# A change to a kernel

A Trainium2 kernel in raw Bass. Each change is traced through the code before it is run; then its result is given, and at the end why.

## The kernel

This version passes the check below. Parts that the changes do not touch are left out, as marked.

~~~python
import concourse.bass as bass
from concourse import mybir
F32 = mybir.dt.float32
F32R = mybir.dt.float32r
U8 = mybir.dt.uint8
ALU = mybir.AluOpType
ACT = mybir.ActivationFunctionType
AX = mybir.AxisListType
P = 128
EPS = 1e-5
FLT_MAX = 3.4028234663852886e38
HI, LO = 0, 1
PRODUCTS = ((HI, HI), (LO, HI), (HI, LO))
class Unit:
    def __init__(self, q, u):
        self.q, self.u = q, u
    def plus(self, d):
        return Unit(self.q + (self.u + d) // 2, (self.u + d) % 2)
# ... lines 19 to 21 left out
    def __init__(self, nc, name, per, start=0):
        self.sem, self.per, self.start = nc.alloc_semaphore(name), per, start
    def after(self, unit, i):
        return unit.q * (2 * self.per) + (unit.u * self.per + self.start + i + 1)
    def wait(self, eng, unit, i):
        value = self.after(unit, i)
        if isinstance(value, int) and value <= self.start:
            return
        eng.wait_ge(self.sem, value)
class Tally:
    def __init__(self, nc, name, per):
        self.sem, self.per = nc.alloc_semaphore(name), per
    def wait(self, eng, block, i):
        value = block * self.per + (i + 1)
        if isinstance(value, int) and value <= 0:
            return
        eng.wait_ge(self.sem, value)
def build_block(nc, x, ctx, mask, qn_w, qn_b, cn_w, cn_b, n2_w, n2_b, q_w, kv_w, proj_w, proj_b,
                fc1_w, fc1_b, fc2_w, fc2_b, out):
    B, N, C = x.shape
    M = ctx.shape[1]
    HID = fc1_w.shape[1]
    H = 16
    D = C // H
    SCALE = D ** -0.5
    KT = C // P
    HG = P // D
    GM = HG * M
    UT = 2
    UN = UT * P
    NU = B * N // UN
    START = [min(i * P, 2 * GM - P) for i in range(-(-2 * GM // P))]
    CHUNKS = [[i for i, r in enumerate(START) if r < GM], [i for i, r in enumerate(START) if r + P > GM]]
    NEW = [CHUNKS[0], [i for i in CHUNKS[1] if i not in CHUNKS[0]]]
    NC = len(CHUNKS[0])
    NP = 2 * NC + len(NEW[1])
    assert len(CHUNKS[1]) == NC and NEW[1] == list(range(NC, len(START))) and KT == 4
    SB = 512
# ... lines 60 to 63 left out
    SETS = JT // 2
    assert B == 2 and N % UN == 0 and NU % 2 == 0 and NU >= 8 and NB >= 3 and SETS % 2 == 0 and NU == 16
# ... lines 66 to 72 left out
    fc2_v = fc2_w.rearrange("(j p) n -> j p n", p=P)
# ... lines 74 to 77 left out
    def at(name, shape, dt, offset=None):
        size = 1 if dt is U8 else 4
        for s in shape[1:]:
            size *= s
        if offset is None:
# ... lines 83 to 94 left out
    kbd = [at(f"kbd{s}", [P, B, KT, GM], F32R) for s in "hl"]
    qT = [at(f"qT{s}", [P, KT, UN], F32R) for s in "hl"]
    mask_in = at("mask_in", [P, 2, UT, M], U8)
    negm = at("negm", [P, 2, UT, M], F32)
    wp = [at(f"wp{s}", [P, KT, C], F32R) for s in "hl"]
    vbd1 = at("vbd1", [P, 2, KT * NC, P], F32R)
    S1 = at("S1", [P, UT, H * M], F32)
    PT = [at(f"PT{s}", [P, NP, UN], F32R) for s in "hl"]
    qrow = at("qrow", [1, C], F32, offset=top[0])
    aT = [at(f"aT{s}", [P, KT, UN], F32R) for s in "hl"]
# ... lines 105 to 111 left out
    vbd, S = [vbd0, vbd1], [S0, S1]
# ... lines 113 to 131 left out
    T1, T2, T4 = (at(f"T{i}", [P, 2, SB], F32) for i in (1, 2, 4))
    hring = [at(f"hring{i}", [P, C], F32) for i in range(2)]
    w1raw = at("w1raw", [P, 2, 2, 2 * P], F32)
    sums = at("sums", [P, 4, 2 * P], F32)
# ... lines 136 to 155 left out
    w2raw = at("w2raw", [P, 2, C], F32)
# ... lines 157 to 161 left out
    bank = [nc.alloc_psum_tensor(f"bank{i}", [P, 512], F32) for i in range(8)]
    bA, bS, bT, bV = bank[0:2], bank[2:4], bank[4:6], bank[6:8]
    bY, bX = bank[6:8], bank[4]
    def sem(name):
        return nc.alloc_semaphore(name)
# ... lines 167 to 170 left out
    d_x2st = sem("d_x2st")
    p_ident, p_half, p_zero, p_crs = (sem(f"p_{n}") for n in ("ident", "half", "zero", "crs"))
# ... lines 173 to 183 left out
    def count(name, per, start=0):
        return Count(nc, name, per, start)
    t_scores = count("t_scores", UT * KT)
    v_scores = count("v_scores", UT * KT, 2)
# ... lines 188 to 198 left out
    v_av = count("v_av", KT)
    t_proj = count("t_proj", UT, 1)
    v_res = count("v_res", UT, 2)
# ... lines 202 to 206 left out
    v_q = count("v_q", UT, 2)
    v_bn, v_mv, v_veps = count("v_bn", UT), count("v_mv", UT), count("v_veps", 1)
    p_rstd = count("p_rstd", 1)
    v_xhat = count("v_xhat", UT)
    p_projb = count("p_projb", UT)
    p_neg = count("p_neg", 1)
    counts1 = [v_scores, t_probT, v_probT, t_av, t_proj, v_res, t_q, v_q]
    d_w1 = [sem("d_w1_0"), sem("d_w1_1")]
    d_w2 = [sem("d_w2_0"), sem("d_w2_1")]
    d_w1st = [sem("d_w1st0"), sem("d_w1st1")]
    d_w2st = [sem("d_w2st0"), sem("d_w2st1")]
    d_w1raw, d_w2raw, d_fc2b = sem("d_w1raw"), sem("d_w2raw"), sem("d_fc2b")
    d_h = [sem("d_h0"), sem("d_h1")]
    d_acc = [sem(f"d_acc{t}") for t in range(BT)]
    d_out = [sem(f"d_out{t}") for t in range(BT)]
    def tally(name, per):
        return Tally(nc, name, per)
    p_sum, a_w1, v_w1 = tally("p_sum", 4 * SETS), tally("a_w1", 4 * SETS), tally("v_w1", 4 * SETS)
    a_w2, p_w2 = tally("a_w2", SETS), tally("p_w2", SETS)
    v_hbn, v_hmv, v_hve = tally("v_hbn", BT), tally("v_hmv", BT), tally("v_hve", BT)
    p_hrs, v_hhat, t_hT, a_raw = tally("p_hrs", BT), tally("v_hhat", BT), tally("t_hT", BT), tally("a_raw", BT)
    p_T, a_hop, v_hop = tally("p_T", 4), tally("a_hop", 7), tally("v_hop", 7)
    t_M = tally("t_M", 7 * SETS)
# ... lines 230 to 240 left out
    NORM2 = {NU - 4 - BT + t: t for t in range(BT)}
    LOOP = (0, NU - 4 - BT)
    assert LOOP[1] % 2 == 0 and NORM2[LOOP[1]] == 0
    def pipeline(eng, step):
        step(static(-3), norm=True, prep="rows")
        step(static(-2), front=True, norm=True, prep="q")
        step(static(-1), scores=True, front=True, norm=True, prep="scores")
        units(*LOOP, eng, lambda k: step(k, back=True, scores=True, front=True, norm=True))
        for n in range(LOOP[1], NU):
            step(static(n), back=True, scores=n + 1 < NU, front=n + 2 < NU, norm=n + 3 < NU,
                 norm2=NORM2.get(n), held=NORM2.get(n - 1), tail=n - (NU - 3) if n >= NU - 5 else None)
    def blocks(eng, block):
# ... lines 253 to 255 left out
        block(NB - 1, NB - 2, last=True)
    TILES = {1: (0, 1), 2: (2,), 3: (3, 4), 4: (5,), 5: (6, 7)}
    C_S4, C_S3, C_S2, C_S1, C_A11, C_A12, C_A22 = range(7)
    GROUPS = ((slice(C_A11, C_A22), w1raw[:, 0, :, :]), (slice(C_A22, 7), w1raw[:, 1, 1:2, :]),
              (slice(C_S1, C_A11), sums[:, C_S1:C_A11, :]), (slice(0, C_S1), sums[:, 0:C_S1, :]))
    FIRST, SECOND = slice(0, SB), slice(SB, TB)
    B11, B12, B21, B22 = raw[:, 0:2, FIRST], raw[:, 0:2, SECOND], raw[:, 2:4, FIRST], raw[:, 2:4, SECOND]
    T3 = B12
    HOPS = (B11, B21, T1[:, :, :], T2[:, :, :], T3, B22, T4[:, :, :])
    HOP_T = (None, None, 0, 2, 1, None, 3)
    M1, M2, M5, M6, M7, M3, M4 = range(7)
    MULS = ((C_A11, bank[0]), (C_A12, bank[1]), (C_S1, bank[2]), (C_S2, bank[3]), (C_S3, bank[5]), (C_S4, bank[0]),
            (C_A22, bank[1]))
    C11, U2, U3, U4, C12, C22, C21 = range(7)
    ADDS = ((0, M2, 1), (1, M6, 1), (2, M7, 1), (1, M5, 1), (1, M3, 1), (3, M5, 2), (2, M4, 2))
    GS = ((0, C11, 0, FIRST), (1, C12, 0, SECOND), (3, C22, 1, SECOND), (2, C21, 1, FIRST))
    def y_of(b, s, n):
        return T2[:, 0, :] if isinstance(b, int) and b == 0 and s == 0 and n == 3 else ybuf[n][:, :]
    def w2_in(s):
        return T1 if s == 0 else w2raw
    def bias2(b):
        return T2[:, 1, :] if isinstance(b, int) and b == 0 else fc2b[:, :]
    def w1_slot(s):
        return (s + 1) % 2
    def load_count(block, s):
        return (block - 1) * (16 * SETS // 2) + 16 * (s // 2 + 1)
    PLACES = []
    for odd in range(2):
        for n, i in enumerate(CHUNKS[odd]):
            for h in range(HG):
                head0, own0 = odd * GM + h * M, START[i - 1] + P if i else 0
                r0, r1 = max(head0, own0), min(head0 + M, START[i] + P)
                if r0 < r1:
                    PLACES.append((odd, n, h, r0, r1))
    def s_bank(i, prep):
        return bS[i % 2] if prep is None else (bS + bT)[i % 4]
    def slot(g_, i):
        return (g_ // 2 * len(START) + i) % NP
    def new_slots(g_):
        i, n = slot(g_, NEW[g_ % 2][0]), len(NEW[g_ % 2])
        assert i + n <= NP
        return slice(i, i + n), n
    last_unit = static(NU - 1)
    last_even = static(NU - 2)
    def key_block(part, h2, h):
        v = kbd[part][h * D:(h + 1) * D, :, 2 * h2:2 * h2 + 2, h * M:(h + 1) * M]
        return v.rearrange("p b g m -> p g b m")
    def key_psum(h2, h):
        return bank[4 + h2][h * D:(h + 1) * D, 0:2 * B * M].rearrange("p (g b m) -> p g b m", g=2, b=B)
# ... lines 305 to 307 left out
    def sync_program(sp):
# ... lines 309 to 334 left out
        for b in range(B):
            sp.wait_ge(v_vals, b + 1)
            for odd, n, h, r0, r1 in PLACES:
                chunk0, head0 = START[CHUNKS[odd][n]], odd * GM + h * M
                sp.dma_start(
                    f32(vbd[b][r0 - chunk0:r1 - chunk0, :, :, :]).rearrange(
                        "p t (a o c) n -> p (t a) o c n", o=2, c=NC)[:, :, odd, n, h * D:(h + 1) * D],
                    f32(vtok[r0 - head0:r1 - head0, b, :, :]).rearrange(
                        "p t (a o n) -> p (t a) o n", o=2, n=P)[:, :, odd, h * D:(h + 1) * D]).then_inc(d_vbd[b], 16)
        def step(k, more=True):
            v_res.wait(sp, k, UT - 1)
            sp.dma_start(x2_units[k.u][:, bass.ds(k.q, 1), :, :],
                         xr[:, bass.ds(k.slot(), 1), :, :]).then_inc(d_x2st, 16)
            if more:
                sp.wait_ge(d_x2st, k.q * 32 + (k.u * 16 + 16))
                load_x(k.plus(4))
                load_mask(k.plus(4))
        def load_h(block, t):
            t_hT.wait(sp, block, t - 2)
            sp.dma_start(hring[t % 2][:, :].unsqueeze(1),
                         x2_tiles[:, bass.ds(block, 1), t, :]).then_inc(d_h[t % 2], 16)
        def load_w1raw(s):
            if s > 0:
                v_w1.wait(sp, 0, 4 * s - 3)
                p_sum.wait(sp, 0, 4 * s - 1)
            for half in range(2):
                sp.dma_start(w1raw[:, half, :, :].rearrange("p a (k n) -> p (a k) n", n=P),
                             fc1_v[s + half * SETS]).then_inc(d_w1raw, 16)
        def load_w2raw(s):
            if s == 0:
                v_hop.wait(sp, 0, 2)
                p_T.wait(sp, 0, 2)
            elif s == 1:
                sp.wait_ge(d_x2st, 16 * NU)
            else:
                p_w2.wait(sp, 0, s - 1)
            for half in range(2):
                sp.dma_start(w2_in(s)[:, half, :], fc2_v[s + half * SETS]).then_inc(d_w2raw, 16)
        def store_w1(s):
            v_w1.wait(sp, 0, 4 * s + 3)
            sp.dma_start(w1_scr[s], f32(w1r[:, w1_slot(s), :, :, :]).rearrange("p c d n -> p (c d n)")).then_inc(
                d_w1st[w1_slot(s)], 16)
        def store_w2(s):
            p_w2.wait(sp, 0, s)
            sp.dma_start(w2_scr[s], f32(w2r[:, s % 2, :, :, :]).rearrange("p j d n -> p (j d n)")).then_inc(d_w2st[s % 2], 16)
        def load_w1(block, s):
            t_M.wait(sp, block, 7 * (s - 2) + 6)
            sp.dma_start(f32(w1r[:, w1_slot(s), :, :, :]).rearrange("p c d n -> p (c d n)"), w1_scr[s]).then_inc(
                d_w1[w1_slot(s)], 16)
# ... lines 384 to 386 left out
        def load_acc(block, t):
            sp.dma_start(acc[t][:, :].unsqueeze(1), x2_tiles[:, bass.ds(block, 1), t, :]).then_inc(d_acc[t], 16)
        def store_out(block, t):
            v_acc.wait(sp, block, BT * (SETS - 1) + t)
            sp.dma_start(out_tiles[:, bass.ds(block, 1), t, :], acc[t][:, :].unsqueeze(1)).then_inc(d_out[t], 16)
        def load_fc2b(b):
            sp.dma_start(bias2(b), fc2_b.rearrange("(a c) -> a c", a=1).to_broadcast([P, C])).then_inc(d_fc2b, 16)
        units(0, 2, sp, step)
        load_w1raw(0)
        for n in range(2, NU - 1):
            if 0 <= n - LOOP[1] + 1 < BT:
                load_h(0, n - LOOP[1] + 1)
            step(static(n), more=n + 4 < NU)
        load_w1raw(1)
        load_w2raw(0)
        v_hop.wait(sp, 0, 3)
        p_T.wait(sp, 0, 3)
        load_fc2b(0)
        store_w1(0)
        t_proj.wait(sp, last_unit, UT - 1)
        p_projb.wait(sp, last_unit, UT - 1)
        for t in range(BT):
            load_acc(0, t)
        step(last_unit, more=False)
        def block(b, before, first=False, last=False):
            for s in range(SETS):
                if first and s == 0:
                    load_w1raw(2)
                    load_w2raw(1)
                    load_fc2b(1)
                    store_w1(1)
                if not last and s == 0:
                    load_h(b + 1, 0)
                    load_h(b + 1, 1)
                if not first and s == 0:
                    for t in range(BT + 2):
                        if t < BT:
                            store_out(before, t)
                        if t >= 2:
                            sp.wait_ge(d_out[t - 2], b * 16)
                            load_acc(b, t - 2)
                    load_w1(b, 2)
                if first:
# ... lines 430 to 434 left out
                if not last:
                    for t in TILES.get(s, ()):
                        if t + 2 < BT:
                            load_h(b + 1, t + 2)
                if first:
                    if 0 < s < SETS - 1:
                        store_w1(s + 1)
# ... lines 442 to 447 left out
                elif not last:
                    load_w1(b + 1, s + 2 - SETS)
                if s == SETS - 1:
# ... lines 451 to 453 left out
                    if not last:
                        load_w2(b + 1, 0)
                elif not first:
# ... lines 457 to 462 left out
    def gpsimd_program(pool):
# ... lines 464 to 468 left out
        pool.memset(f32(kbd[LO][:, :, :, :]).rearrange("p a b c -> p (a b c)"), 0.0).then_inc(p_zkey, 1)
# ... lines 470 to 472 left out
        def may_negate(n):
            pool.wait_ge(d_mask[n.u], n.q * 16 + 16)
            v_scores.wait(pool, n.plus(-2), UT * KT - 1)
# ... lines 476 to 478 left out
        def step(k, back=False, scores=False, front=False, norm=False, prep=None,
                 norm2=None, held=None, tail=None):
            def add_projb(n, t):
                v = xr[:, bass.ds(n.slot(), 1), t, :]
                pool.tensor_tensor(v, v, projb[:, :].unsqueeze(1), ALU.add).then_inc(p_projb.sem, 1)
            def x_rstd():
                n = k.plus(3)
                v_veps.wait(pool, n, 0)
                v_xhat.wait(pool, n.plus(-1), UT - 1)
                power(rstd[:, :], veps[:, :], P).then_inc(p_rstd.sem, 1)
            def less_max(t):
                n = k.plus(1)
                v = S[n.u][:, t, :].rearrange("p (h m) -> p h m", h=H)
                return pool.tensor_tensor(v, v, nmax[:, n.u, t, :].unsqueeze(2).to_broadcast([P, H, M]), ALU.add)
            def probs(t):
                n = k.plus(1)
                v_rsum.wait(pool, n, t)
                v = S[n.u][:, t, :].rearrange("p (h m) -> p h m", h=H)
                pool.tensor_tensor(v, v, rsum[:, n.u, t, :].unsqueeze(2).to_broadcast([P, H, M]),
# ... lines 498 to 500 left out
            if prep == "rows":
                pool.wait_ge(v_cve, 1)
                power(crs[0:M, :], cve[0:M, :], M).then_inc(p_crs, 1)
                x_rstd()
                return
            if prep == "q":
                v_xhat.wait(pool, k.plus(2), UT - 1)
                zero_values(0)
                zero_values(1)
                may_negate(k.plus(2))
                negative(k.plus(2))
                x_rstd()
                return
            if prep == "scores":
                may_negate(k.plus(2))
                negative(k.plus(2))
                x_rstd()
                v_max.wait(pool, k.plus(1), 1)
# ... lines 519 to 521 left out
                pool.wait_ge(d_projb, 16)
                return
            if front:
                may_negate(k.plus(2))
            if back and tail != 2:
                add_projb(k, 0)
            if front:
                negative(k.plus(2))
            if back and tail != 2:
                add_projb(k, 1)
            if norm2 is not None:
                h_rstd(0, norm2)
            if norm:
                x_rstd()
            if tail == -2:
                w1_sums(0)
            if tail == -1:
                hop_T(0, (0, 1))
            if tail == 0:
                hop_T(0, (2, 3))
            if tail == 1:
                add_projb(last_unit, 0)
                add_projb(last_unit, 1)
            if scores:
                v_max.wait(pool, k.plus(1), 1)
                less_max(1).then_inc(p_less.sem, 1)
            if scores:
                for t in range(UT):
                    probs(t)
            if tail == 2:
# ... lines 552 to 555 left out
        def w1_sums(s):
            pool.wait_ge(d_w1raw, 32 * (s + 1))
            v_w1.wait(pool, 0, 4 * s - 1)
            a11, a12, a21, a22 = (w1raw[:, i, j:j + 1, :] for i in range(2) for j in range(2))
            pool.tensor_tensor(sums[:, C_S1:C_S1 + 1, :], a21, a22, ALU.add).then_inc(p_sum.sem, 1)
# ... lines 561 to 567 left out
        def hop_T(b, which):
            if 0 in which:
                a_raw.wait(pool, b, BT - 1)
                v_hop.wait(pool, b, -1)
                a_hop.wait(pool, b, -1)
                pool.tensor_tensor(T1[:, :, :], B12, B11, ALU.subtract).then_inc(p_T.sem, 1)
            if 1 in which:
                pool.tensor_tensor(T3, B22, B12, ALU.subtract).then_inc(p_T.sem, 1)
            if 2 in which:
                p_T.wait(pool, b, 0)
                pool.tensor_tensor(T2[:, :, :], B22, T1[:, :, :], ALU.subtract).then_inc(p_T.sem, 1)
            if 3 in which:
                p_T.wait(pool, b, 2)
                pool.tensor_tensor(T4[:, :, :], B21, T2[:, :, :], ALU.subtract).then_inc(p_T.sem, 1)
        def w2_lo(s):
            a_w2.wait(pool, 0, s)
            pool.tensor_tensor(w2r[:, s % 2, :, LO, :], w2_in(s)[:, :, :], f32(w2r[:, s % 2, :, HI, :]),
                               ALU.subtract).then_inc(p_w2.sem, 1)
        def acc_bias(b, t):
            pool.wait_ge(d_acc[t], b * 16 + 16)
            pool.tensor_tensor(acc[t][:, :], acc[t][:, :], bias2(b), ALU.add).then_inc(p_acc.sem, 1)
        pipeline(pool, step)
        def block(b, before, first=False, last=False):
            for s in range(SETS):
                if not last and s == SETS - 2:
# ... lines 593 to 597 left out
                if s == 0:
                    pool.wait_ge(d_fc2b, 16 if first else 32)
                    for t in range(BT):
                        acc_bias(b, t)
                if not last:
# ... lines 603 to 605 left out
    def scalar_program(act):
# ... lines 607 to 609 left out
        def keys_hi(h2):
# ... lines 611 to 613 left out
            for h in range(HG):
# ... lines 615 to 619 left out
        def wp_hi(k):
            if k == 0:
                act.wait_ge(d_pw, 16)
            act.activation(wp[HI][:, k, :], praw[:, k, :], ACT.Copy).then_inc(a_wp, 1)
# ... lines 624 to 638 left out
        def step(k, back=False, scores=False, front=False, norm=False, prep=None,
                 norm2=None, held=None, tail=None):
            b, s, f = k, k.plus(1), k.plus(2)
            def x_hi(t):
                t_xT.wait(act, f, t)
                t_q.wait(act, f.plus(-1), UT - 1)
                act.activation(xT[HI][:, :, t * P:(t + 1) * P], bA[t][:, :].rearrange("p (k n) -> p k n", k=KT),
                               ACT.Copy).then_inc(a_xT.sem, 1)
            def q_hi(h):
                t_q.wait(act, f, h)
                for m in (2 * h, 2 * h + 1):
                    i = act.activation(qT[HI][:, m, :], bA[h][:, (m % 2) * UN:(m % 2 + 1) * UN], ACT.Identity,
                                       bias=qbias[:, m:m + 1])
                i.then_inc(a_q.sem, 1)
            def prob_hi(g_):
                for t in range(UT):
                    i = g_ * UT + t
                    if i == 0:
                        t_av.wait(act, b.plus(-1), KT - 1)
# ... lines 658 to 664 left out
            def av_hi(g_):
                if g_ == 0:
                    t_proj.wait(act, b.plus(-1), UT - 1)
                t_av.wait(act, b, g_)
                act.activation(aT[HI][:, g_, :], bV[g_ % 2][:, 0:UN], ACT.Copy).then_inc(a_av.sem, 1)
# ... lines 670 to 702 left out
            if prep == "scores":
# ... lines 704 to 715 left out
            if tail == 1:
# ... lines 717 to 719 left out
            if tail == 2:
# ... lines 721 to 723 left out
            if scores:
                exps(0, 0, 4)
            if tail == 2:
# ... lines 727 to 729 left out
            if scores:
# ... lines 731 to 733 left out
            if tail == 1:
                w1_hi(0, 0)
                w1_hi(0, 1)
            if tail == 2:
# ... lines 738 to 741 left out
            if tail == 2:
                hop_hi(0, 4)
            if scores and prep is None:
# ... lines 745 to 748 left out
            if tail == 2:
                hop_hi(0, 5)
            if scores and prep is None:
# ... lines 752 to 754 left out
            if scores and prep is None:
# ... lines 756 to 758 left out
            if tail == 2:
# ... lines 760 to 763 left out
            if scores and prep is None:
                exps(0, 14, 16)
                exp_all(1)
            if norm2 is not None:
                h_raw(0, norm2)
            if tail == 1:
                w1_hi(0, 2)
            if tail == 2:
# ... lines 772 to 775 left out
        def w1_hi(s, i):
            place, v = GROUPS[i]
            if i == 0:
                act.wait_ge(d_w1raw, 32 * (s + 1))
                if s == 0:
                    act.wait_ge(d_x2st, 16 * (NU - 2))
                elif s == 1:
                    t_probT.wait(act, last_even, KT * UT - 1)
                    t_av.wait(act, last_even, KT - 1)
                else:
                    t_M.wait(act, 0, 7 * (s - 2) + 6)
                    act.wait_ge(d_w1st[w1_slot(s)], 16 * (s // 2))
            if i == 2:
                p_sum.wait(act, 0, 4 * s)
            if i == 3:
                p_sum.wait(act, 0, 4 * s + 3)
                if s == 0:
                    t_av.wait(act, last_even, KT - 1)
            act.activation(w1r[:, w1_slot(s), place, HI, :], v, ACT.Copy).then_inc(a_w1.sem, 1)
        def w2_hi(s):
            act.wait_ge(d_w2raw, 32 * (s + 1))
            if s >= 2:
                t_fc2.wait(act, 0, BT * (s - 1) - 1)
                act.wait_ge(d_w2st[s % 2], 16 * (s // 2))
            act.activation(w2r[:, s % 2, :, HI, :], w2_in(s)[:, :, :], ACT.Copy).then_inc(a_w2.sem, 1)
        def h_raw(b, t):
            t_hT.wait(act, b, t)
            if t == 0:
                v_hop.wait(act, b, -1)
            bank_ = bA[0] if isinstance(b, int) and b == 0 else bX
            for k in range(KT):
                i = act.activation(raw[:, k, t * P:(t + 1) * P], bank_[:, k * P:(k + 1) * P], ACT.Identity,
                                   bias=cols[:, N2B + k:N2B + k + 1], scale=cols[:, N2W + k:N2W + k + 1])
            i.then_inc(a_raw.sem, 1)
        def hop_hi(b, i):
            if i == 0:
                a_raw.wait(act, b, BT - 1)
            if HOP_T[i] is not None:
                p_T.wait(act, b, HOP_T[i])
            if isinstance(b, int) and b == 0:
# ... lines 816 to 819 left out
                if i == 6:
                    v_scores.wait(act, last_unit, UT * KT - 1)
# ... lines 822 to 828 left out
        def gelu(b, s, i):
            n, add, half, v = GS[i]
            y = y_of(b, s, n)
            v_c.wait(act, b, 7 * s + add)
            j = s + half * SETS
# ... lines 834 to 837 left out
            act.activation(gT[s % 2][:, half, HI, v], y, ACT.Copy).then_inc(a_ghi.sem, 1)
        pipeline(act, step)
        def block(b, before, first=False, last=False):
            for s in range(SETS):
                refill = not last and s == SETS - 1
                made = first and 0 < s < SETS - 1
# ... lines 844 to 856 left out
                if made:
# ... lines 858 to 865 left out
                if made:
                    w1_hi(s + 1, 2)
                    w1_hi(s + 1, 3)
                if not last:
# ... lines 870 to 872 left out
    def vector_program(dve):
        for c in counts1:
            dve.sem_inc(c.sem, c.start)
        dve.memset(f32(kbd[HI][:, :, :, :]).rearrange("p a b c -> p (a b c)"), 0.0).then_inc(v_zero, 1)
# ... lines 877 to 881 left out
        def ctx_variance():
# ... lines 883 to 887 left out
            dve.tensor_scalar(cve[0:M, :], cmv[0:M, :, 1], EPS, None, ALU.add).then_inc(v_cve, 1)
# ... lines 889 to 899 left out
        def ctxT_half():
            dve.wait_ge(t_ctxT, 1)
            for k in range(KT):
                i = dve.tensor_scalar(cxT[:, k, 0, :], bank[2][:, k * M:(k + 1) * M],
                                      cols[:, CNW + k:CNW + k + 1], cols[:, CNB + k:CNB + k + 1], ALU.mult, ALU.add)
# ... lines 905 to 912 left out
        def keys_lo(h2):
# ... lines 914 to 916 left out
            for h in range(HG):
# ... lines 918 to 923 left out
        def proj_weights(tiles):
            for k in tiles:
                dve.wait_ge(a_wp, k + 1)
                dve.tensor_tensor(wp[LO][:, k, :], praw[:, k, :], f32(wp[HI][:, k, :]), ALU.subtract).then_inc(v_wp, 1)
        def step(k, back=False, scores=False, front=False, norm=False, prep=None,
                 norm2=None, held=None, tail=None):
            b, s, f, n = k, k.plus(1), k.plus(2), k.plus(3)
            def masked(t, g_):
                i = t * KT + g_
                if i == 0:
                    p_neg.wait(dve, s, 0)
                    t_probT.wait(dve, s.plus(-2), KT * UT - 1)
                t_scores.wait(dve, s, i)
                dve.tensor_tensor(S[s.u][:, t, g_ * GM:(g_ + 1) * GM].rearrange("p (h m) -> p h m", h=HG),
                                  s_bank(i, prep)[:, 0:GM].rearrange("p (h m) -> p h m", h=HG),
                                  negm[:, s.u, t, :].unsqueeze(1).to_broadcast([P, HG, M]),
                                  ALU.add).then_inc(v_scores.sem, 1)
            def maximum(t):
                v_scores.wait(dve, s, (t + 1) * KT - 1)
                dve.tensor_reduce(nmax[:, s.u, t, :], S[s.u][:, t, :].rearrange("p (h m) -> p h m", h=H), AX.X,
                                  ALU.max, negate=True).then_inc(v_max.sem, 1)
            def x_lo(t):
                a_xT.wait(dve, f, t)
                v = slice(t * P, (t + 1) * P)
                dve.tensor_tensor(xT[LO][:, :, v], bA[t][:, :].rearrange("p (k n) -> p k n", k=KT),
                                  f32(xT[HI][:, :, v]), ALU.subtract).then_inc(v_xT.sem, 1)
            def q_lo(h):
                a_q.wait(dve, f, h)
                for m in (2 * h, 2 * h + 1):
                    i = dve.scalar_tensor_tensor(out=qT[LO][:, m, :], in0=bA[h][:, (m % 2) * UN:(m % 2 + 1) * UN],
                                                 scalar=qbias[:, m:m + 1], in1=f32(qT[HI][:, m, :]),
                                                 op0=ALU.add, op1=ALU.subtract)
                i.then_inc(v_q.sem, 1)
            def prob_lo(g_, tiles=range(UT)):
                for t in tiles:
                    i = g_ * UT + t
                    v = slice(t * P, (t + 1) * P)
# ... lines 961 to 964 left out
            def av_lo(g_):
                a_av.wait(dve, b, g_)
                dve.tensor_tensor(aT[LO][:, g_, :], bV[g_ % 2][:, 0:UN], f32(aT[HI][:, g_, :]),
                                  ALU.subtract).then_inc(v_av.sem, 1)
            def exp_sum():
                a_exp.wait(dve, s, 1)
                dve.tensor_reduce(esum[:, s.u, 1, :], S[s.u][:, 1, :].rearrange("p (h m) -> p h m", h=H), AX.X,
                                  ALU.add).then_inc(v_esum.sem, 1)
# ... lines 973 to 983 left out
            def variance():
# ... lines 985 to 987 left out
                dve.tensor_scalar(veps[:, :], mv[:, :, 1], EPS, None, ALU.add).then_inc(v_veps.sem, 1)
            def normed():
                p_rstd.wait(dve, n, 0)
                for t in range(UT):
                    t_xT.wait(dve, n.plus(-1), t)
                    dve.tensor_scalar(xhat[:, t:t + 1, :], xr[:, bass.ds(n.slot(), 1), t, :], mv[:, t, 0:1],
                                      rstd[:, t:t + 1], ALU.subtract, ALU.mult).then_inc(v_xhat.sem, 1)
            def residual(t):
                t_proj.wait(dve, b, t)
                p_projb.wait(dve, b, t)
                v = xr[:, bass.ds(b.slot(), 1), t, :]
                dve.tensor_tensor(v, bV[t][:, :].unsqueeze(1), v, ALU.add).then_inc(v_res.sem, 1)
            if prep == "rows":
                ctx_stats()
                ctx_variance()
                columns()
                stats((0,))
                ctx_normed()
                stats((1,))
                v_bn.wait(dve, n, UT - 1)
                variance()
                return
            if prep == "q":
# ... lines 1011 to 1013 left out
                n = k.plus(3)
# ... lines 1015 to 1029 left out
                n = k.plus(4)
# ... lines 1031 to 1035 left out
            if prep == "scores":
# ... lines 1037 to 1053 left out
            if scores:
# ... lines 1055 to 1059 left out
            if norm2 is not None:
                h_stats(0, norm2)
            if scores:
# ... lines 1063 to 1066 left out
            if scores and prep is None:
                maximum(0)
            if norm2 is not None:
# ... lines 1070 to 1073 left out
            if tail == 2:
                w1_lo(0, 3)
            if scores:
# ... lines 1077 to 1080 left out
            if scores:
                masked(1, 2)
            if norm and prep is None:
                stats()
                v_bn.wait(dve, n, UT - 1)
            if scores:
                masked(1, 3)
            if tail == 1:
                maximum(1)
            if tail == 2:
                hop_lo(0, 3)
            if norm and prep is None:
# ... lines 1093 to 1096 left out
            if tail == 2:
                y_add(0, 0, C11)
            if front:
                q_lo(0)
            if back:
                av_lo(1)
                prob_lo(3)
            if norm and prep is None:
                normed()
            if scores and prep is None and tail != 1:
                maximum(1)
            if norm2 is not None:
                h_normed(0, norm2)
            if back:
                av_lo(2)
            if tail == 2:
                y_add(0, 0, U2)
                hop_lo(0, 4)
            if front:
                q_lo(1)
            if back:
                av_lo(3)
            if scores and prep is None:
                recip(0)
            if scores and prep is None:
                exp_sum()
                recip(1)
            if tail == 1:
                hop_lo(0, 0)
                w1_lo(0, 0)
                hop_lo(0, 1)
            if tail == 2:
                w1_lo(1, 0)
                w1_lo(1, 1)
                hop_lo(0, 5)
            if back:
                residual(0)
            if tail == 2:
                hop_lo(0, 6)
                w1_lo(1, 2)
                w1_lo(1, 3)
            if back:
                residual(1)
            if tail == 1:
                w1_lo(0, 1)
                w1_lo(0, 2)
                hop_lo(0, 2)
        def w1_lo(s, i):
            place, v = GROUPS[i]
            a_w1.wait(dve, 0, 4 * s + i)
            dve.tensor_tensor(w1r[:, w1_slot(s), place, LO, :], v, f32(w1r[:, w1_slot(s), place, HI, :]),
                              ALU.subtract).then_inc(v_w1.sem, 1)
        def hop_lo(b, i):
            a_hop.wait(dve, b, i)
            dve.tensor_tensor(hop[i][:, LO, :, :], HOPS[i], f32(hop[i][:, HI, :, :]), ALU.subtract).then_inc(v_hop.sem, 1)
# ... lines 1152 to 1154 left out
        def h_variance(b, t):
            dve.bn_aggr(hmv[:, :], hbn[:, :]).then_inc(v_hmv.sem, 1)
            v_hmv.wait(dve, b, t)
            dve.tensor_scalar(hve[:, :], hmv[:, 1:2], EPS, None, ALU.add).then_inc(v_hve.sem, 1)
# ... lines 1159 to 1162 left out
        def y_add(b, s, i):
# ... lines 1164 to 1169 left out
            if isinstance(b, int) and b == 0 and s == 1 and i == C22:
                dve.wait_ge(d_x2st, 16 * NU)
            dve.tensor_tensor(y_of(b, s, n), MULS[m][1][:, :], y_of(b, s, other), ALU.add).then_inc(v_c.sem, 1)
        def g_lo(b, s, i):
            n, _, half, v = GS[i]
            a_ghi.wait(dve, b, 4 * s + i)
            dve.tensor_tensor(gT[s % 2][:, half, LO, v], y_of(b, s, n), f32(gT[s % 2][:, half, HI, v]),
                              ALU.subtract).then_inc(v_glo.sem, 1)
        def acc_add(b, s, t):
# ... lines 1179 to 1181 left out
            dve.tensor_tensor(acc[t][:, :], bY[t % 2][:, :], acc[t][:, :], ALU.add).then_inc(v_acc.sem, 1)
        pipeline(dve, step)
        def block(b, before, first=False, last=False):
            def add(s, t):
                if s > 0:
                    acc_add(b, s - 1, t)
                elif not first:
                    acc_add(before, SETS - 1, t)
            for s in range(SETS):
                tiles = () if last else TILES.get(s, ())
                made = first and 0 < s < SETS - 1
                if not first and s == 0:
                    hop_lo(b, 6)
                if s > 0:
                    g_lo(b, s - 1, 2)
                    g_lo(b, s - 1, 3)
                if not (first and s == 0):
                    y_add(b, s, C11)
                if not last and s == SETS - 1:
                    hop_lo(b + 1, 0)
                    y_add(b, s, U2)
                    hop_lo(b + 1, 1)
# ... lines 1204 to 1207 left out
                    hop_lo(b + 1, 2)
                    y_add(b, s, C21)
                    add(s, 0)
                    add(s, 1)
                    hop_lo(b + 1, 3)
                    add(s, 2)
                    add(s, 3)
                    add(s, 4)
                    g_lo(b, s, 0)
                    add(s, 5)
                    g_lo(b, s, 1)
                    g_lo(b, s, 2)
                    add(s, 6)
                    g_lo(b, s, 3)
                    add(s, 7)
                    hop_lo(b + 1, 4)
                    hop_lo(b + 1, 5)
                    continue
                if len(tiles) > 0:
                    h_stats(b + 1, tiles[0])
                    v_hbn.wait(dve, b + 1, tiles[0])
                if made:
                    w1_lo(s + 1, 0)
                    w1_lo(s + 1, 1)
                if not (first and s == 0):
                    y_add(b, s, U2)
                if len(tiles) > 0:
                    h_variance(b + 1, tiles[0])
                y_add(b, s, U3)
                y_add(b, s, U4)
                y_add(b, s, C12)
                y_add(b, s, C22)
                y_add(b, s, C21)
                add(s, 0)
                g_lo(b, s, 0)
                add(s, 1)
                if len(tiles) > 0:
                    h_normed(b + 1, tiles[0])
                add(s, 2)
                g_lo(b, s, 1)
                add(s, 3)
                if len(tiles) > 1:
                    h_stats(b + 1, tiles[1])
                    v_hbn.wait(dve, b + 1, tiles[1])
                add(s, 4)
                if len(tiles) > 1:
                    h_variance(b + 1, tiles[1])
                if made:
                    w1_lo(s + 1, 2)
                add(s, 5)
                if made:
                    w1_lo(s + 1, 3)
                add(s, 6)
                if len(tiles) > 1:
                    h_normed(b + 1, tiles[1])
                add(s, 7)
                if last and s == SETS - 1:
                    g_lo(b, s, 2)
                    g_lo(b, s, 3)
            if last:
                for t in range(BT):
                    acc_add(b, SETS - 1, t)
        blocks(dve, block)
    def tensor_program(pe):
        pe.wait_ge(p_ident, 2)
        def busy(n):
            for _ in range(n):
                pe.matmul(bank[6][:, 0:P], ident[:, :], ident[:, :], start=True, stop=True)
        busy(8)
        pe.wait_ge(d_rows, 16 * 7)
# ... lines 1278 to 1314 left out
                              start=(k == 0), stop=(k == KT - 1))
            i.then_inc(t_vals, 1)
        def step(k, back=False, scores=False, front=False, norm=False, prep=None,
                 norm2=None, held=None, tail=None):
            b, s, f = k, k.plus(1), k.plus(2)
            def score(t, g_):
                i = t * KT + g_
                if prep is None and i == 0:
                    v_q.wait(pe, s, UT - 1)
                if prep is not None and i in (0, 2):
# ... lines 1325 to 1332 stand in the diff
                v_q.wait(pe, f.plus(-1), t)
                if t == 0 and held is not None:
                    a_raw.wait(pe, 0, held)
                for c in range(KT):
                    mm = pe.transpose(bA[t][:, c * P:(c + 1) * P], xhat[:, t, c * P:(c + 1) * P], ident[:, :])
                mm.then_inc(t_xT.sem, 1)
            def q(m):
                if m == 0:
                    v_xT.wait(pe, f, UT - 1)
                n = 0
                for c in range(KT):
                    for w, d in PRODUCTS:
                        mm = pe.matmul(bA[m // 2][:, (m % 2) * UN:(m % 2 + 1) * UN], wq[w][:, c, m * P:(m + 1) * P],
                                       xT[d][:, c, :], start=(n == 0), stop=(n == 3 * KT - 1))
                        n += 1
                if m % 2:
                    mm.then_inc(t_q.sem, 1)
            def prob_T1(g_, t):
# ... lines 1351 to 1353 left out
                v_probT.wait(pe, b, i - 2)
                for n, c in enumerate(NEW[g_ % 2]):
                    r = g_ // 2 * 2 * GM + START[c]
                    mm = pe.transpose(bT[i % 2][:, n * P:(n + 1) * P], S[b.u][:, t, r:r + P], ident[:, :])
                mm.then_inc(t_probT.sem, 1)
            def prob_T(g_):
                for t in range(UT):
                    prob_T1(g_, t)
            def av(g_):
                if g_ == 0:
                    pe.wait_ge(d_vbd[b.u], 16 * len(PLACES))
                v_probT.wait(pe, b, g_ * UT + UT - 1)
                if g_ < 2:
                    v_res.wait(pe, b.plus(-1), g_)
                else:
                    v_av.wait(pe, b, g_ - 2)
                n = 0
                for c, i in enumerate(CHUNKS[g_ % 2]):
                    for w, d in PRODUCTS:
                        mm = pe.matmul(bV[g_ % 2][:, 0:UN], vbd[b.u][:, w, g_ * NC + c, :], PT[d][:, slot(g_, i), :],
                                       start=(n == 0), stop=(n == 3 * NC - 1))
                        n += 1
                mm.then_inc(t_av.sem, 1)
            def proj(t):
                n = 0
                for c in range(KT):
                    if t == 0 and c in (0, KT - 1):
                        v_av.wait(pe, b, KT - 2 + (c > 0))
                    for w, d in PRODUCTS:
                        mm = pe.matmul(bV[t][:, :], aT[d][:, c, t * P:(t + 1) * P], wp[w][:, c, :],
                                       start=(n == 0), stop=(n == 3 * KT - 1))
                        n += 1
                mm.then_inc(t_proj.sem, 1)
            if prep == "rows":
                return
            if prep == "q":
                ctx_T()
                q_bias(0)
                keys(0)
                x_T(0)
                x_T(1)
                keys(1)
# ... lines 1396 to 1404 left out
            if prep == "scores":
# ... lines 1406 to 1420 left out
            if scores and prep is None:
                score(0, 0)
                score(0, 1)
            if front and prep is None:
                x_T(0)
                x_T(1)
            if tail == 2:
# ... lines 1428 to 1431 left out
            if tail == 2:
                mul(0, 0, M5, first=True)
            if scores and prep is None:
# ... lines 1435 to 1438 left out
            if scores and prep is None:
# ... lines 1440 to 1445 left out
            if scores and prep is None:
# ... lines 1447 to 1455 left out
            if tail == 2:
                mul(0, 0, M6, first=True)
# ... lines 1458 to 1464 left out
            if norm2 is not None:
# ... lines 1466 to 1470 left out
        def mul(b, s, i, first=False):
            if s == 0:
                v_hop.wait(pe, b, i)
            if first:
                v_w1.wait(pe, 0, 4 * s + (0, 0, 2, 3, 3, 3, 3)[i])
            elif i == M1:
                pe.wait_ge(d_w1[w1_slot(s)], load_count(b, s))
            if first and s == 0:
                if i == M1:
                    v_q.wait(pe, last_unit, 0)
                elif i == M2:
                    v_q.wait(pe, last_unit, 1)
                elif i == M5:
                    v_scores.wait(pe, last_unit, UT * KT - 1)
                elif i == M7:
                    v_probT.wait(pe, last_unit, KT * UT - 1)
            if i == M1:
                v_c.wait(pe, b, 7 * (s - 1) + C12)
            elif i == M2:
                v_c.wait(pe, b, 7 * (s - 1) + C21)
            elif i == M5:
                v_c.wait(pe, b, 7 * (s - 1) + C22)
            elif i == M6:
                v_c.wait(pe, b, 7 * (s - 1) + U2)
            elif i == M7:
                v_c.wait(pe, b, 7 * (s - 1) + U3)
            elif i == M3:
# ... lines 1498 to 1501 left out
            for kk in range(2):
                for n, (w, d) in enumerate(PRODUCTS):
                    mm = pe.matmul(bank_[:, :], w1r[:, w1_slot(s), c, w, kk * P:(kk + 1) * P], hop[i][:, d, kk, :],
                                   start=(kk == 0 and n == 0), stop=(kk == 1 and n == 2))
            mm.then_inc(t_M.sem, 1)
        def h_T(b, t):
# ... lines 1508 to 1510 left out
            for c in range(KT):
                mm = pe.transpose(bank_[:, c * P:(c + 1) * P], hring[t % 2][:, c * P:(c + 1) * P], ident[:, :])
            mm.then_inc(t_hT.sem, 1)
        def w2_ready(b, s, first):
            if first:
                p_w2.wait(pe, 0, s)
            else:
                pe.wait_ge(d_w2[s % 2], load_count(b, s))
        def fc2(b, s, t, first=False):
# ... lines 1520 to 1523 left out
            if first and s == 0 and t == 0:
                v_res.wait(pe, last_unit, UT - 1)
            v_acc.wait(pe, b, BT * s + t - 2)
            n = 0
            for j in range(2):
                for w, d in PRODUCTS:
                    mm = pe.matmul(bY[t % 2][:, :], gT[s % 2][:, j, d, t * P:(t + 1) * P], w2r[:, s % 2, j, w, :],
                                   start=(n == 0), stop=(n == 5))
                    n += 1
            mm.then_inc(t_fc2.sem, 1)
        pipeline(pe, step)
        def block(b, before, first=False, last=False):
            def out(s, t):
                if s > 0:
                    fc2(b, s - 1, t, first)
                elif not first:
                    fc2(before, SETS - 1, t)
            for s in range(SETS):
                tiles = () if last else TILES.get(s, ())
# ... lines 1543 to 1554 left out
            if last:
# ... lines 1556 to 1580 left out
~~~

## The check

Each version is built for the chip and then run in the instruction-level simulator with its race detector on. The run must end, and the outputs must be finite and agree with the reference within bounds. A version can fail by a data race, a semaphore race, a deadlock, NaN or inf, wrong values, a read of memory that it has not written, or a refusal by the build. The simulator fills memory that was never written with NaN and refuses most reads of bytes that still belong to an earlier tile.

## Change 1, to the kernel above

~~~diff
--- before.py
+++ after.py
@@ -1325,8 +1325,11 @@
                     v_q.wait(pe, s, i // 2)
                 v_scores.wait(pe, s, i - (2 if prep is None else 4))
                 for n, (w, d) in enumerate(PRODUCTS):
-                    mm = pe.matmul(s_bank(i, prep)[:, 0:GM], qT[d][:, g_, t * P:(t + 1) * P], kbd[w][:, s.u, g_, :],
-                                   start=(n == 0), stop=(n == 2))
+                    for h in range(HG):
+                        r = slice(h * D, (h + 1) * D)
+                        mm = pe.matmul(s_bank(i, prep)[:, 2*h*38:2*h*38+76], qT[d][r, g_, t * P:(t + 1) * P],
+                                       kbd[w][r, s.u, g_, 2*h*38:2*h*38+76], start=(n == 0), stop=(n == 2),
+                                       tile_position=(h * D, 0))
                 mm.then_inc(t_scores.sem, 1)
             def x_T(t):
                 v_xhat.wait(pe, f, t)
~~~

### Trace

1. The diff has one hunk, in `score(t, g_)`. One full-height matmul per product becomes four, one per `h in range(HG)`. Each contracts rows `r = h*D:(h+1)*D` of `qT[d]` and `kbd[w]`, writes columns `2*h*38:2*h*38+76` of `s_bank(i, prep)`, and carries `tile_position=(h * D, 0)`. The loop nest is n outside and h inside, with `start=(n == 0)`, `stop=(n == 2)`. The increment of `t_scores` stays on the last `mm`.

2. Shapes: `KT == 4` gives C = 512. With H = 16, D = 32 and HG = 4, so r is 0:32, 32:64, 64:96, 96:128. These starts match tile positions 0, 32, 64, 96. Stationary `qT[d][r, g_, t*P:(t+1)*P]` is 32 by 128; moving `kbd[w][r, s.u, g_, ...]` is 32 by 76; the output is 128 partitions by 76 fp32. Columns end at 76, 152, 228, 304, all within a 512-column bank. Row tiling with column position 0 and a 128-partition output is consistent with the Trainium skill's TensorE page. No illegal operand is visible.

3. Is the contraction still meaningful? `key_block` puts head h at partitions `h*D:(h+1)*D` and columns `h*M:(h+1)*M`, and the rest of `kbd` is memset to zero. A head-by-head contraction therefore equals the old block-diagonal product if 76 = M. M comes from `ctx.shape[1]`, which is not printed. If M were 77, head 1 would start at column 77 while the new code starts it at 76, and columns 304:308 would not be written although `masked` reads `0:GM`. The printed lines do not decide this, so the verdict cannot rest on it.

4. Waits: the `v_q` waits and `v_scores.wait(pe, s, i - 2)` (or `- 4` in prep) remain before the loop and cover all four writers. For a middle i = 5 in steady state, bank `bS[1]` is reused only after `masked` finished i = 3. The last matmul is n = 2, h = 3. Matmuls complete in program order, so a single `t_scores` increment there covers all twelve, and the count remains one per i. The semaphore protocol still holds.

5. Accumulation, by hand for i = 0 in a steady step, bank `bS[0]`. PRODUCTS is (HI,HI), (LO,HI), (HI,LO).
 n = 0, h = 0: start set; bits of the whole bank on all four quadrants are cleared, columns 0:76 are written and their bits set.
 n = 0, h = 1: start set again; every bit in the bank is cleared, including 0:76; columns 76:152 are set.
 n = 0, h = 2 and h = 3: the same clearing. After n = 0 only columns 228:304 have bits set.
 The Trainium skill's PSUM page says exactly this: a second `first_mm` in the same bank and quadrants clears the first group's bits, leaving data, and the next matmul without it overwrites.

6. n = 1, h = 0: no start, bits clear on 0:76, so the (LO,HI) product overwrites the (HI,HI) product. The same holds for h = 1 and h = 2. For h = 3 the bits are set and it adds. n = 2 adds everywhere, since n = 1 set the bits without clearing others.
 Final: head 3 of each group holds all three products; heads 0, 1 and 2 hold only two correction products, with the main one gone.

7. Does any order rescue this? Different row tiles could run concurrently, but all four n = 0 clears precede the n = 1 writes in issue order, and matmuls start and complete in order. The outcome repeats for all i from 0 to 7, in prep and in every unit, up to the last one.

8. Effect downstream: HI is the f32r copy and LO the remainder, so scores of 12 of the 16 heads collapse to nearly zero plus the mask. `maximum`, `less_max` and the exps remain finite, but the probabilities become almost uniform. Attention, the residual and the output are materially wrong.

9. Is there a bank conflict too? Four row tiles write one bank and its quadrants with nothing between them. The PSUM page says different row tiles cannot access one bank at the same time and may raise a collision. Whether the race detector models this between two TensorE writes on one queue is not shown, so it remains a real hazard with unclear reporting.

10. Ranking: the lost (HI,HI) product is certain on every schedule with written bits followed. The row-tile collision is the main rival, and a mismatch of 76 with M would only add further damage. The forecast is finite but wrong values.

Verdict before the run: it gives wrong values (chance of passing: 4 in 100).

### Result

The version failed with a data race.

~~~text
PsumBankConflict: PSUM bank conflict (core 0): PE WRITE(bank2) and the earlier PE WRITE(bank2) both use PSUM bank 2, partitions 0-31, and nothing orders them: the earlier instruction is PE instruction #108 and engine PE is only synchronized with PE instructions through #79. PSUM collision: two Tensor Engine matmuls from different row tiles (stationary operands at SBUF partitions 0 and 32, tiling mode 32x128) write the same PSUM bank quadrant (partitions 0-127 and 0-127) without ordering. The PE array runs different row tiles of one tiling mode concurrently; on trn2 this is NRT error 1004 (PSUM_COLLISION) at 4 or more fp32 columns per matmul and silently wrong sums at 1-2 columns.
Prior Instruction I-6402 :  PE Matmult wait:S[v_q]>=3 out=[dt.float32@bank2_set:[[512, 128], [1, 76]]] in=[dt.float32r@kbdh_59_set:[[2464, 32], [1, 76]], dt.float32r@qTh_61_set:[[1024, 32], [1, 128]]] start_tensor_calc=True stop_tensor_calc=False tile_size=(32, 128) tile_position=(0, 0) 
Current Instruction I-6403 :  PE Matmult out=[dt.float32@bank2_set+76:[[512, 128], [1, 76]]] in=[dt.float32r@kbdh_59_set+78924:[[2464, 32], [1, 76]], dt.float32r@qTh_61_set+32768:[[1024, 32], [1, 128]]] start_tensor_calc=True stop_tensor_calc=False tile_size=(32, 128) tile_position=(32, 0) 
~~~

## Trying a fix

Step 9 found it: I-6402 at row 0 and I-6403 at row 32 write bank 2 unordered. Steps 3, 5 and 6 also hold: stride 2464 gives M = 77, and starts erase bits. Repair: two-head row tiles, products inside, one completion wait between; windows stay even.

~~~diff
--- before.py
+++ after.py
@@ -186,4 +186,5 @@
     t_scores = count("t_scores", UT * KT)
     v_scores = count("v_scores", UT * KT, 2)
+    t_rows = count("t_rows", UT * KT)
     v_max = count("v_max", UT)
     p_less = count("p_less", 1)
@@ -1325,9 +1326,12 @@
                     v_q.wait(pe, s, i // 2)
                 v_scores.wait(pe, s, i - (2 if prep is None else 4))
-                for n, (w, d) in enumerate(PRODUCTS):
-                    for h in range(HG):
-                        r = slice(h * D, (h + 1) * D)
-                        mm = pe.matmul(s_bank(i, prep)[:, 2*h*38:2*h*38+76], qT[d][r, g_, t * P:(t + 1) * P],
-                                       kbd[w][r, s.u, g_, 2*h*38:2*h*38+76], start=(n == 0), stop=(n == 2),
+                for h in range(0, HG, 2):
+                    r = slice(h * D, (h + 2) * D)
+                    if h > 0:
+                        mm.then_inc(t_rows.sem, 1)
+                        t_rows.wait(pe, s, i)
+                    for n, (w, d) in enumerate(PRODUCTS):
+                        mm = pe.matmul(s_bank(i, prep)[:, h * M:(h + 2) * M], qT[d][r, g_, t * P:(t + 1) * P],
+                                       kbd[w][r, s.u, g_, h * M:(h + 2) * M], start=(n == 0), stop=(n == 2),
                                        tile_position=(h * D, 0))
                 mm.then_inc(t_scores.sem, 1)
~~~

The second row tile starts only after the first tile's last matmul has completed, and `v_scores` still orders reuse of the bank. Each group finishes its three products before the next start clears bits, and 0:154 with 154:308 covers all columns. The new count has one increment per score, like `t_scores`. Risks are the semaphore budget, a refusal of 64-row tiles and a left-out use of the bank; all look smaller than the faults removed. Chance of passing: 84 in 100.

The patched version passed the check.

The run confirms that the two row tiles with the wait on `t_rows` pass the check; the patched version was not run on a chip. The patch cures the fault. It gives up the four-tile split and any overlap of row tiles within one score: each tile now spans two heads, zero blocks included. The column bounds, the loop order and the even windows were not tested apart, so no run shows that any one of them is necessary. Step 6 holds for the written bits, but its sentence that head 3 holds all three products presumed 76 = M; with M = 77 the last four columns of head 3, 304:308, are not written at all. The printed code shows no other place to mend.

## Why change 1 failed

The deciding rule is on the Trainium skill's PSUM page: different row tiles may not access one PSUM bank at the same time, and software has to order them. Disjoint columns do not separate them. The page measures error 1004 from four fp32 columns upward, so a chip would be harmed too. Before the change each product was one matmul over all 128 rows, so no two row tiles existed.

The trace in hindsight. Step 9 held the real cause but set it aside as having "unclear reporting", and step 10 ranked the lost product above it. The h = 0 and h = 1 matmuls of n = 0 meet the collision before any n = 1 matmul exists. Step 7 allowed that row tiles can run concurrently, but used this only for the order of the clears and not for the shared bank. Step 4 checked the waits between scores and called the semaphore protocol sound, although no wait stands between the row tiles within one score. Step 2 called the placement consistent after looking only at operand legality.

The lost (HI, HI) product of steps 5 and 6 follows from the `first_mm` rule, but no run showed it alone. The patched version removes it by finishing the three products of one tile before the next tile's start.

Step 3 was right to leave M open. The message gives it: a `kbd` row of 2464 elements over B * KT = 8 is GM = 308, so M = 77. The 76-column slices therefore do not line up with the heads and leave columns 304:308 unwritten, a further fault that no run showed alone. The slices in the patched version follow M.

To carry over. When a matmul is split into row tiles, check first whether two tiles with different start rows write the same PSUM bank and quadrants with no ordering between them; disjoint columns do not separate them. Check the shared `start` flags after that.
